# A change to a kernel

A Trainium2 kernel in raw Bass. Each change is traced through the code before it is run; then its result is given, and at the end why.

## The inputs

From the reference program:

~~~python
kernel_name = 'mk_seq_preln_d1_jaxref_r4_5c32e5'
_drawn_inputs = setup_inputs
def setup_inputs(seed: int=0):
    np.random.seed(seed)
    _w = jnp.asarray
    def _L0_attn_setup():
        import jax, jax.numpy as jnp
        import numpy as np
        B, T, D, C = (4, 2048, 256, 64)
        key = jax.random.key(seed)
        k1, k2, k3 = jax.random.split(key, 3)
        out = jax.random.normal(k1, (B, T, D), jnp.float32)
        W_write = jax.random.normal(k2, (D, D), jnp.float32) / np.float32(np.sqrt(D))
        W_read = jax.random.normal(k3, (D, D), jnp.float32) / np.float32(np.sqrt(D))
        decay = jnp.float32(4.6)
        log_alpha = jnp.log(jnp.float32(0.03))
        return {'out': out, 'W_write': W_write, 'W_read': W_read, 'decay': decay, 'log_alpha': log_alpha}
    _L0_attn_in = _L0_attn_setup()
    def _L0_ffn_setup():
        import jax, jax.numpy as jnp
        import numpy as np
        HID = 256
        INTER = 1024
        RDIM = 128
        HEADS = 4
        NUM_EXPERTS = 4096
        NUM_KEYS = 128
        TOPK = 8
        B, T = (2, 512)
        key = jax.random.key(seed)
        ks = jax.random.split(key, 8)
        s = lambda fan_in: 1.0 / np.sqrt(fan_in)
        return {'hidden_states': jax.random.normal(ks[0], (B, T, HID), jnp.float32), 'Wq': jax.random.normal(ks[1], (HEADS * RDIM, HID), jnp.float32) * s(HID), 'keys': jax.random.normal(ks[2], (HEADS, NUM_KEYS, 2, RDIM // 2), jnp.float32) * s(RDIM // 2), 'down_embed': jax.random.normal(ks[3], (NUM_EXPERTS, HID), jnp.float32) * 0.02, 'up_embed': jax.random.normal(ks[4], (NUM_EXPERTS, HID), jnp.float32) * 0.02, 'Wg': jax.random.normal(ks[5], (INTER, HID), jnp.float32) * s(HID), 'Wu': jax.random.normal(ks[6], (INTER, HID), jnp.float32) * s(HID), 'Wd': jax.random.normal(ks[7], (HID, INTER), jnp.float32) * s(INTER)}
    _L0_ffn_in = _L0_ffn_setup()
    _d = {'L0_attn_out': _L0_attn_in['out'], 'L0_attn_W_write': _L0_attn_in['W_write'], 'L0_attn_W_read': _L0_attn_in['W_read'], 'L0_attn_decay': _L0_attn_in['decay'], 'L0_attn_log_alpha': _L0_attn_in['log_alpha'], 'L0_ffn_Wq': _L0_ffn_in['Wq'], 'L0_ffn_keys': _L0_ffn_in['keys'], 'L0_ffn_down_embed': _L0_ffn_in['down_embed'], 'L0_ffn_up_embed': _L0_ffn_in['up_embed'], 'L0_ffn_Wg': _L0_ffn_in['Wg'], 'L0_ffn_Wu': _L0_ffn_in['Wu'], 'L0_ffn_Wd': _L0_ffn_in['Wd']}
    _x0 = _d['L0_attn_out']
    _d['L0_attn_out'] = jax.random.normal(jax.random.fold_in(jax.random.key(seed), 1), (8, 512, 256), dtype=_x0.dtype)
    del _x0
    return _d
def setup_inputs(seed=0):
    import zlib
    import numpy as np
    out = dict(_drawn_inputs(seed))
    spreads = {}
    factors = {'L0_ffn_Wq': 8.0, 'L0_ffn_keys': 8.0, 'L0_ffn_down_embed': 8.0, 'L0_ffn_up_embed': 8.0}
    for name, (base, spread) in spreads.items():
        noise = np.random.default_rng([zlib.crc32(name.encode()), seed]).standard_normal(out[name].shape)
        drawn = base * np.exp(spread * noise) if base else spread * noise
        out[name] = jnp.asarray(drawn.astype(out[name].dtype))
    for name, factor in factors.items():
        out[name] = (out[name] * factor).astype(out[name].dtype)
    return out
~~~

## The kernel

This version passes the check below. Parts that the changes do not touch are left out, as marked.

~~~python
from contextlib import ExitStack
import concourse.bass as bass
from concourse import mybir
ALU = mybir.AluOpType
ACT = mybir.ActivationFunctionType
F32, F16, I32, U32 = mybir.dt.float32, mybir.dt.float16, mybir.dt.int32, mybir.dt.uint32
AX_X = mybir.AxisListType.X
P = 128
NB, T, D = 8, 512, 256
NQ = T // P
KC = D // P
INTER, NIC = 1024, 1024 // P
HEADS, NK, TOPK, HALF = 4, 128, 8, 64
PAIRS = HEADS * TOPK
NE = 4096
# ... lines 16 to 21 stand in the diff
P_SCALE = 2.0 ** 12
ROWS, SCORES, READS, ROWS2 = 1, 4, 5, 6
RSQRT_SEED = 0x5F3759DF
EXPONENT = 0x7F800000
PIECE = 1024
NPIECE = 2 * KC * NE // PIECE
TABLE_AT = 8
RANKS_BEFORE = 6
MAX_SEQ = (1, 5)
SPLITS = {5: range(0, NPIECE // 2), 6: range(NPIECE // 2, NPIECE)}
# ... lines 32 to 38 stand in the diff
        X1_AT = NQ * D + KC * (T + 2) + NQ * D + NQ * T - P * 6 + T + KC * D
        SECOND = X1_AT + NQ * D + 16 * P + 2 * NI * TH + 5 * 4 * D
        arena = ctx.enter_context(nc.sbuf_tensor("arena", [P, ARENA], F32))
        embs = ctx.enter_context(nc.sbuf_tensor("embs", [P, 2 * KC * NE], F32))
# ... lines 43 to 49 stand in the diff
        def sem(name):
            if name not in sems:
                sems[name] = ctx.enter_context(nc.semaphore(name))
            return sems[name]
        class Region:
            def __init__(self, whole, start=0):
                self.whole, self.at = whole, start
            def take(self, n, dt=F32):
                words = n if dt in (F32, I32, U32) else n // 2
                v = self.whole[:, self.at:self.at + words]
                self.at += words
                assert self.at <= self.whole.shape[1], self.at
                return v if dt == F32 else v.bitcast(dt)
        raw_emb = embs[:, :]
        parts = embs[:, :].bitcast(F16).rearrange("p (m s c) -> p m s c", m=NPIECE, s=2)
# ... lines 65 to 67 left out
        def up_w(s, i):
            n = PIECE // D
            return parts[:, NPIECE // 2 + i // n, s, (i % n) * D:(i % n + 1) * D]
        e = Region(embs)
        raw_gu = e.take(2 * KC * INTER)
        raw_wd = e.take(NIC * D)
        kf32 = e.take(KC * 2 * HEADS * NK)
        wq_sb = e.take(8 * D)[0:HALF].rearrange("p (g d) -> p g d", g=8)
        keys_sb = e.take(8 * NK)[0:HALF].rearrange("p (g k) -> p g k", g=8)
        ww_sb = e.take(KC * D).rearrange("p (k d) -> p k d", k=KC)
        wr_sb = e.take(KC * D).rearrange("p (k d) -> p k d", k=KC)
# ... lines 79 to 81 left out
        xin = a.take(NQ * D).rearrange("p (q d) -> p q d", q=NQ)
        xT = a.take(KC * (T + 2)).rearrange("p (k t) -> p k t", k=KC)
        v_sb = a.take(NQ * D).rearrange("p (q d) -> p q d", q=NQ)
        x2n = v_sb
        xhat = arena[:, a.at:a.at + NQ * D].rearrange("p (q d) -> p q d", q=NQ)
        att = [a.take(T - P * s) for s in range(NQ)]
        decay_tab = a.take(T)
        wc = a.take(KC * D).rearrange("p (k d) -> p k d", k=KC)
        x1 = a.take(NQ * D).rearrange("p (q d) -> p q d", q=NQ)
        kf_s = a.take(2 * KC * 2 * HEADS * NK, F16).rearrange("p (s k n) -> p s k n", s=2, k=KC)
        wgu_s = a.take(4 * KC * INTER, F16).rearrange("p (s g k n) -> p s g k n", s=2, g=2, k=KC)
        sim = a.take(NQ * 8 * NK).rearrange("p (q g k) -> p q g k", q=NQ, g=8)
        wd_s = a.take(2 * NIC * D, F16).rearrange("p (s c d) -> p s c d", s=2, c=NIC)
        x1k = a.take(NQ * D).rearrange("p (q d) -> p q d", q=NQ)
        x2s = a.take(2 * KC * T, F16).rearrange("p (s k t) -> p s k t", s=2, k=KC)
        h_s = a.take(2 * NIC * T, F16).rearrange("p (s c t) -> p s c t", s=2, c=NIC)
# ... lines 98 to 103 left out
        a.at = max(a.at, SECOND)
        x1m = a.take(NQ * D).rearrange("p (q d) -> p q d", q=NQ)
        top = a.take(2 * NQ * HEADS * TOPK).rearrange("p (g q h k) -> p g q h k", g=2, q=NQ, h=HEADS)
        topi = a.take(2 * NQ * HEADS * TOPK, U32).rearrange("p (g q h k) -> p g q h k", g=2, q=NQ, h=HEADS)
        comb = a.take(HEADS * 64).rearrange("p (h a b) -> p h a b", h=HEADS, a=TOPK)
        best = a.take(NQ * PAIRS).rearrange("p (q h k) -> p q h k", q=NQ, h=HEADS)
        besti = a.take(NQ * PAIRS, U32)
        rank_of = [a.take(NQ * PAIRS, U32) for _ in range(2)]
        topf = a.take(2 * NQ * HEADS * TOPK).rearrange("p (g c r) -> p g c r", g=2, r=8)
        hit = [a.take(NQ * PAIRS * 8).rearrange("p (g k r) -> p g k r", k=8, r=8) for _ in range(2)]
        hit2 = a.take(NQ * PAIRS * 8).rearrange("p (g k r) -> p g k r", k=8, r=8)
        pick = [v.bitcast(F32) for v in rank_of]
        past = a.take(NQ * PAIRS)
        esub = a.take(NQ * PAIRS)
        esum = a.take(NQ * HEADS)
# ... lines 119 to 133 stand in the diff
        g_s = c.take(2 * 2 * 2 * TH, F16).rearrange("p (n s i t) -> p n s i t", n=2, s=2, i=2)
        res = c.take(2 * 2 * D).rearrange("p (n u d) -> p n u d", n=2, u=2)
        fin = c.take(2 * 2 * D).rearrange("p (n u d) -> p n u d", n=2, u=2)
        assert c.at == SECOND
        def col(n, k=1):
            return scal[:, n:n + k]
        KF, WG, WU, WD_, DN, UP = range(6)
        mx, mxr, pw, rp, ws = (8 * n for n in range(5))
        SIM_OUT, GATE_IN, H_SCALE, MLP_OUT, Z_IN, PROB, EXP_OUT = range(40, 47)
        DEC, LA, NEG, POS, NAB, EXPN, LNN, LOGG, ALPHA = range(48, 57)
        def weight_parts(m):
            return (kf_s[:, m].rearrange("p k n -> p (k n)"), wgu_s[:, m, 0].rearrange("p k n -> p (k n)"),
                    wgu_s[:, m, 1].rearrange("p k n -> p (k n)"), wd_s[:, m].rearrange("p c d -> p (c d)"))
        def after(b, h, n):
            return b + (h + n) // 2, (h + n) % 2
        x_q = x.rearrange("b (q t) d -> b t q d", t=P)
        x1_q = x1_d.rearrange("b (q t) d -> b t q d", t=P)
        def at(v, b):
            return v[bass.ds(b, 1)]
        block = ctx.enter_context(nc.Block())
        @block.sync
        def _(sp):
            def load_x(b):
                sp.dma_start(xin, at(x_q, b).rearrange("o t q d -> (o t) q d")).then_inc(sem("x_in"), 16)
            load_x(0)
# ... lines 159 to 165 stand in the diff
            sp.dma_start(raw_gu[:, 0:KC * INTER], wg).then_inc(sem("mlp_in"), 16)
            sp.dma_start(raw_gu[:, KC * INTER:2 * KC * INTER], wu).then_inc(sem("mlp_in"), 16)
            sp.dma_start(raw_wd, wd).then_inc(sem("mlp_in"), 16)
            def prefetch(b):
                sp.wait_ge(sem("xin_used"), b + 1)
                load_x(b + 1)
            def store_x2(b):
                for n in range(2):
                    sp.wait_ge(sem(f"att_free{n}"), 6 * b + ROWS2)
                sp.dma_start(x2_d[bass.ds(b, 1)].rearrange("o p s k t -> (o p) s k t"), x2s).then_inc(sem("x2_out"), 16)
            def store_rows(b):
                sp.wait_ge(sem("sim_free0"), 6 * b + 6)
                sp.wait_ge(sem("sim_free1"), 5 * b + 5)
                sp.dma_start(at(x1_q, b).rearrange("o t q d -> (o t) q d"), x1m).then_inc(sem("x1_out"), 16)
            def store_table(b):
# ... lines 181 to 188 stand in the diff
                if not first:
                    store_table(b - 1)
                if not last:
                    prefetch(b + 1)
                store_x2(b + 1)
                store_rows(b)
            sp.wait_ge(sem("mlp_lo"), 3)
            sp.wait_ge(sem("kf_lo"), 1)
            sp.wait_ge(sem("decay_tab"), 1)
            sp.wait_ge(sem("wc"), 1)
            for n in range(4):
                sp.dma_start(raw_emb[:, n * LOOK:(n + 1) * LOOK], emb[:, n * LOOK:(n + 1) * LOOK]).then_inc(sem("emb_in"), 16)
            sequence(0, first=True)
            with sp.Fori(1, NB - 2) as b:
                sequence(b)
            sequence(NB - 2, last=True)
            sp.wait_ge(sem("t2_full"), 2 * NB)
# ... lines 206 to 217 stand in the diff
                for q in range(NQ):
                    sp.dma_start(res[(q % 2) * TQ:(q % 2 + 1) * TQ, h, q // 2], rows(x1_d, b, h, q)).then_inc(sem(f"res_in{h}"), 16)
            def store(b, h):
                sp.wait_ge(sem("fin"), 4 * b + 2 * h + 2)
                for q in range(NQ):
                    sp.dma_start(rows(out, b, h, q), fin[(q % 2) * TQ:(q % 2 + 1) * TQ, h, q // 2]).then_inc(sem(f"stored{h}"), 16)
            for h in range(2):
                load_tab(0, h)
                load_tile(0, h)
            store_table(NB - 2)
            store_rows(NB - 1)
            sp.wait_ge(sem("x1_out"), 16 * NB)
            sp.wait_ge(sem("down_full"), 2 * NB)
            sp.wait_ge(sem("emb_lo"), NPIECE)
# ... lines 232 to 238 stand in the diff
                load_tab(b + 1, 0)
                sp.wait_ge(sem("z"), 32 * b + 16)
                load_tile(b + 1, 0)
                sp.wait_ge(sem("a_built"), 8 * b + 8)
                sp.wait_ge(sem("b_built"), 8 * b + 8)
                load_tab(b + 1, 1)
                store(b, 0)
                load_res(b + 1, 0)
                sp.wait_ge(sem("z"), 32 * b + 32)
                load_tile(b + 1, 1)
                store(b, 1)
                load_res(b + 1, 1)
# ... lines 251 to 255 left out
        def _(pe):
            pe.wait_ge(sem("const_in"), 160)
            for ec in range(KC):
                for k in range(KC):
                    last = pe.matmul(bank[0][:, ec * D:(ec + 1) * D], ww_sb[:, k, ec * P:(ec + 1) * P], wr_sb[:, k, :],
# ... lines 261 to 263 left out
            for dc in range(KC):
                for g in range(8):
                    last = pe.matmul(bank[4 + 2 * dc + g // 4][:, (g % 4) * NK:(g % 4 + 1) * NK],
# ... lines 267 to 270 left out
            def transpose_rows(src, b, k, ready, full):
                pe.wait_ge(sem(ready), b + 1)
                for kc in range(KC):
                    bank_free(kc, b, k)
                    for q in range(NQ):
                        last = pe.transpose(bank[kc][:, q * P:(q + 1) * P], src[:, q, kc * P:(kc + 1) * P], ident[:, :])
# ... lines 277 to 279 left out
            def values_scores(b):
# ... lines 281 to 283 left out
                for n in range(2):
                    bank_free(n, b, 1)
                    for q in (2 * n, 2 * n + 1):
                        for k in range(KC):
                            last = pe.matmul(bank[n][:, (q % 2) * D:(q % 2 + 1) * D], xT[:, k, 1 + q * P:1 + (q + 1) * P],
                                             wc[:, k, :], start=(k == 0), stop=(k == KC - 1))
                    last.then_inc(sem("v_full"), 1)
                for s in range(NQ):
                    bank_free(s % 2, b, 2 + s // 2)
                    for k in range(KC):
                        last = pe.matmul(bank[s % 2][:, 0:T - P * s], xT[:, k, s * P:(s + 1) * P], xT[:, k, 1 + s * P:1 + T],
                                         start=(k == 0), stop=(k == KC - 1))
                    last.then_inc(sem("s_full"), 1)
            def reads(b):
                for n in range(2):
                    pe.wait_ge(sem(f"att_free{n}"), 6 * b + SCORES)
                for n in range(2):
                    bank_free(n, b, 4)
                    for q in (2 * n, 2 * n + 1):
                        for s in range(q + 1):
                            last = pe.matmul(bank[n][:, (q % 2) * D:(q % 2 + 1) * D], att[s][:, (q - s) * P:(q - s + 1) * P],
                                             v_sb[:, s, :], start=(s == 0), stop=(s == q))
                    last.then_inc(sem("r_full"), 1)
            def t2(b):
                transpose_rows(x2n, b, 5, "x2n", "t2_full")
            def similarities(b):
                for n in range(2):
                    pe.wait_ge(sem(f"att_free{n}"), 6 * b + ROWS2)
                for q in range(NQ):
                    for n in range(2):
                        pe.wait_ge(sem(f"sim_free{n}"), (6 - n) * b + q)
                        last = three(bank[2 + n][:, :], lambda s, k: x2s[:, s, k, q * P:(q + 1) * P],
                                     lambda s, k: kf_s[:, s, k, n * 512:(n + 1) * 512])
                        last.then_inc(sem("sim_full"), 1)
# ... lines 318 to 326 left out
            def mlp_up(b, c):
                pe.wait_ge(sem(f"mlp_free{c % 2}"), 4 * b + c // 2)
                for g in range(2):
                    last = three(bank[4 + 2 * (c % 2) + g][:, :], lambda s, k: wgu_s[:, s, g, k, c * P:(c + 1) * P],
                                 lambda s, k: x2s[:, s, k])
                last.then_inc(sem("gu_full"), 1)
            def mlp_down(b):
                for n in range(2):
                    pe.wait_ge(sem(f"sim_free{n}"), (6 - n) * b + 5 - n)
                    for q in (2 * n, 2 * n + 1):
                        last = three(bank[2 + n][:, (q % 2) * D:(q % 2 + 1) * D],
# ... lines 338 to 341 left out
            def table_t(b, n, bank_sem, uses):
# ... lines 343 to 345 left out
                for m in range(3):
                    last = pe.transpose(bank[n][:, m * P:(m + 1) * P], table[:, m, :], ident[:, :])
                last.then_inc(sem("tab_full"), 1)
            def z(b, h, s):
                pe.wait_ge(sem(f"z_free{s % 2}"), 16 * b + 8 * h + s // 2)
                if s == 0:
                    pe.wait_ge(sem(f"x2_in{h}"), 16 * b + 16)
                for i in range(2):
                    last = three(bank[2 + s % 2][:, i * TH:(i + 1) * TH], lambda m, k: down_w(m, k, 2 * s + i),
                                 lambda m, k: x2_sb[:, h, m, k, :])
                last.then_inc(sem("z"), 1)
            def scatter(b, h, s):
                c = s // 4
                n = s % 2
                if s % 4 == 0:
# ... lines 361 to 371 stand in the diff
                if s == 0:
                    pe.wait_ge(sem(f"sum_free{h}"), 2 * b)
                for i in range(2):
                    for u in range(2):
                        for m, w in HALVES:
                            last = pe.matmul(bank[4 + 2 * h + u][:, 0:D], g_s[:, s % 2, m, i, u * P:(u + 1) * P],
                                             up_w(w, 2 * s + i), start=(s == 0 and i == 0 and (m, w) == (0, 0)),
                                             stop=(s == NI // 2 - 1 and i == 1 and (m, w) == HALVES[-1]))
                last.then_inc(sem("up"), 1)
            pe.wait_ge(sem("wc"), 1)
            t1(0)
            values_scores(0)
# ... lines 384 to 447 left out
        def _(act):
# ... lines 449 to 457 left out
            copy(wc.rearrange("p k d -> p (k d)"), bank[0][:, :], col(ALPHA)).then_inc(sem("wc"), 1)
# ... lines 459 to 467 left out
            def xT_out(b):
                for k in range(KC):
                    act.wait_ge(sem("t1_full"), 2 * b + k + 1)
                    copy(xT[:, k, 1:1 + T], bank[k][:, :]).then_inc(sem(f"att_free{k}"), 1)
            def v_out(b):
                for n in range(2):
                    act.wait_ge(sem("v_full"), 2 * b + n + 1)
                    copy(v_sb[:, 2 * n:2 * n + 2].rearrange("p q d -> p (q d)"), bank[n][:, :]).then_inc(sem(f"att_free{n}"), 1)
            def x2_hi(b):
                act.wait_ge(sem("x2_out"), 16 * b)
                for k in range(KC):
                    act.wait_ge(sem("t2_full"), 2 * b + k + 1)
                    act.activation(x2s[:, 0, k], bank[k][:, :], ACT.Copy, scale=X_SCALE).then_inc(sem("x2_hi"), 1)
            def sim_out(b, q):
                for n in range(2):
                    act.wait_ge(sem("sim_full"), 8 * b + 2 * q + n + 1)
                    if n == 0 and q == 0:
                        act.wait_ge(sem("topped"), NQ * b)
                    copy(sim[:, q, 4 * n:4 * n + 4].rearrange("p g k -> p (g k)"), bank[2 + n][:, :],
                         col(SIM_OUT)).then_inc(sem(f"sim_free{n}"), 1)
            def silu_gate(b, c):
                act.wait_ge(sem("gu_full"), NIC * b + c + 1)
                act.wait_ge(sem(f"mlp_free{c % 2}"), 4 * b + c // 2)
                act.activation(gate[:, c % 2], bank[4 + 2 * (c % 2)][:, :], ACT.Silu, scale=col(GATE_IN)).then_inc(sem("gate"), 1)
            def h_hi(b, c):
                act.wait_ge(sem(f"mlp_free{c % 2}"), 4 * b + c // 2 + 1)
                act.wait_ge(sem("down_full"), 2 * b)
                copy(h_s[:, 0, c], h32[:, c % 2]).then_inc(sem("h_hi"), 1)
            def exp_scores(b):
                act.wait_ge(sem("esub"), b + 1)
# ... lines 498 to 504 stand in the diff
                               ACT.Copy, scale=P_SCALE).then_inc(sem("tab_hi"), 1)
            normalise(xhat, xin, 0, "ln1", "xhat")
            act.wait_ge(sem("kf_full"), 1)
            for k in range(4):
                copy(kf32[:, k * 512:(k + 1) * 512], bank[4 + k][:, :]).then_inc(sem("kf32"), 1)
            xT_out(0)
            v_out(0)
            act.wait_ge(sem("w_scales"), 1)
            act.wait_ge(sem("kf32"), 4)
            kp, gp, up_, dp = weight_parts(0)
            copy(kp, kf32, col(ws + KF)).then_inc(sem("w_hi"), 1)
            copy(gp, raw_gu[:, 0:KC * INTER], col(ws + WG)).then_inc(sem("w_hi"), 1)
# ... lines 517 to 524 left out
            def sequence(b, first=False, last=False):
                pieces = list(SPLITS.get(b, ())) if isinstance(b, int) else []
# ... lines 527 to 563 left out
                act.wait_ge(sem("scaled"), m + 1)
                copy(parts[:, m, 0], scaled[:, m % 2]).then_inc(sem("emb_hi"), 1)
            def silu_of(b, h, s):
                act.wait_ge(sem("z"), 32 * b + 16 * h + s + 1)
                act.wait_ge(sem(f"s_free{s % 2}"), 16 * b + 8 * h + s // 2)
                act.activation(silu_z[:, s % 2], bank[2 + s % 2][:, :], ACT.Silu, scale=col(Z_IN)).then_inc(sem(f"z_free{s % 2}"), 1)
            def g_hi(b, h, s):
                act.wait_ge(sem(f"s_free{s % 2}"), 16 * b + 8 * h + s // 2 + 1)
                if not (isinstance(b, int) and b == h == s == 0):
                    act.wait_ge(sem("up"), 32 * b + 16 * h + s - 1)
                copy(g_s[:, s % 2, 0].rearrange("p i t -> p (i t)"), g32[:, s % 2]).then_inc(sem("g_hi"), 1)
            def p_out(b, h, s):
# ... lines 576 to 582 stand in the diff
                    n, m = divmod(s + 1, 16)
                    if n <= rest:
                        g_hi(*after(b, h, n), m)
                    n, m = divmod(s + 2, 16)
                    if n <= rest:
                        silu_of(*after(b, h, n), m)
                    if n + 1 <= rest:
                        p_out(*after(b, h, n + 1), m)
                    if table_at == s + 1:
                        exp_scores(NB - 1)
                    if table_at == s:
                        tab_hi(NB - 1, 6)
# ... lines 595 to 620 left out
        def _(dve):
# ... lines 622 to 628 left out
            def split(dst, src, scale, hi):
                return dve.scalar_tensor_tensor(dst, src, scale, hi, ALU.mult, ALU.subtract)
            def step_past():
                dve.sem_inc(sem("dve_steps"), 1)
            def rsqrt(link, step_between=lambda: None):
                link(dve.tensor_scalar(ve, mv[:, :, 1], EPS, None, ALU.add))
                link(dve.tensor_scalar(nh, ve, -0.5, None, ALU.mult))
                link(dve.tensor_scalar(r0.bitcast(I32), ve.bitcast(I32), 1, None, ALU.arith_shift_right))
                link(dve.tensor_scalar(r1.bitcast(I32), r0.bitcast(I32), -1.0, float(RSQRT_SEED), ALU.mult, ALU.add))
                step_between()
                r = r1
                for _ in range(3):
                    link(dve.tensor_tensor(r0, r, r, ALU.mult))
                    link(dve.tensor_tensor(r0, r0, nh, ALU.mult))
                    o = r2 if r is r1 else r1
                    link(dve.scalar_tensor_tensor(o, r0, 1.5, r, ALU.add, ALU.mult))
# ... lines 645 to 654 left out
            def shift(r, done):
                dve.scalar_tensor_tensor(r0, mv[:, :, 0], -1.0, r, ALU.mult, ALU.mult).then_inc(sem(done), 1)
# ... lines 657 to 663 left out
            def masks(b):
# ... lines 665 to 667 left out
                for s in range(NQ):
                    dve.wait_ge(sem("s_full"), NQ * b + s + 1)
                    dve.tensor_tensor(att[s], bank[s % 2][:, 0:T - P * s], decay_tab[:, 0:T - P * s], ALU.mult).then_inc(sem(f"att_free{s % 2}"), 1)
            def add_reads(b):
                dve.wait_ge(sem("xsum"), b + 1)
                dve.wait_ge(sem("x2n"), b)
                dve.wait_ge(sem("x1_kept"), b)
                for n in range(2):
                    dve.wait_ge(sem("r_full"), 2 * b + n + 1)
                    dve.tensor_tensor(x1[:, 2 * n:2 * n + 2].rearrange("p q d -> p (q d)"), bank[n][:, :],
# ... lines 678 to 687 left out
            def x2_lo(b):
                for k in range(KC):
                    dve.wait_ge(sem("x2_hi"), 2 * b + k + 1)
                    split(x2s[:, 1, k], bank[k][:, :], X_SCALE, x2s[:, 0, k]).then_inc(sem(f"att_free{k}"), 1)
            def top8_halves(b, q):
# ... lines 693 to 703 left out
                dve.tensor_tensor(comb, top[:, 0, q, :, :].unsqueeze(3).to_broadcast([P, HEADS, 8, 8]),
                                  top[:, 1, q, :, :].unsqueeze(2).to_broadcast([P, HEADS, 8, 8]), ALU.add).then_inc(sem("top_chain"), 1)
# ... lines 706 to 726 left out
            def ranks(b):
# ... lines 728 to 733 left out
                for g in range(2):
                    dve.tensor_tensor(hit[g], rank_of[g].rearrange("p (g k) -> p g k", k=8).unsqueeze(3).to_broadcast([P, NQ * HEADS, 8, 8]),
                                      rank[:, :].unsqueeze(1).unsqueeze(1).to_broadcast([P, NQ * HEADS, 8, 8]),
                                      ALU.is_equal).then_inc(sem("hit"), 1)
                dve.tensor_copy(topf, topi.rearrange("p g q h r -> p g (q h) r")).then_inc(sem("hit"), 1)
                bq = best.rearrange("p q h k -> p (q h) k")
                dve.tensor_tensor(esub.rearrange("p (g k) -> p g k", k=8), bq, bq[:, :, 0:1].to_broadcast([P, NQ * HEADS, 8]),
                                  ALU.subtract).then_inc(sem("esub"), 1)
            def indices(b):
# ... lines 743 to 745 left out
                dve.tensor_scalar(past, pick[0], float(NI), float(P - 1), ALU.is_ge, ALU.mult).then_inc(sem("past"), 1)
                dve.tensor_scalar(table[:, 0], pick[0], float(NI - 1), None, ALU.min)
                dve.wait_ge(sem("past"), b + 1)
                dve.tensor_tensor(table[:, 1], pick[1], past, ALU.max).then_inc(sem("indices"), 1)
            def softmax(b):
# ... lines 751 to 756 left out
                dve.tensor_tensor(table[:, 2, :].rearrange("p (g k) -> p g k", k=8), e3,
                                  esum.unsqueeze(2).to_broadcast([P, NQ * HEADS, 8]), ALU.mult).then_inc(sem("probs"), 1)
            def hidden(b, c):
                dve.wait_ge(sem("gate"), NIC * b + c + 1)
                dve.wait_ge(sem("h_lo"), NIC * b + max(c - 1, 0))
                dve.scalar_tensor_tensor(h32[:, c % 2], bank[5 + 2 * (c % 2)][:, :], col(H_SCALE), gate[:, c % 2],
                                         ALU.mult, ALU.mult).then_inc(sem(f"mlp_free{c % 2}"), 1)
            def add_mlp(b, half):
                dve.wait_ge(sem("x1_out"), 16 * b)
                dve.wait_ge(sem("x1_kept"), b + 1)
                for q in (2 * half, 2 * half + 1):
                    dve.wait_ge(sem("down_full"), 2 * b + q // 2 + 1)
                    last = dve.scalar_tensor_tensor(x1m[:, q], bank[2 + q // 2][:, (q % 2) * D:(q % 2 + 1) * D], col(MLP_OUT),
                                                    x1k[:, q], ALU.mult, ALU.add)
                last.then_inc(sem(f"sim_free{half}"), 1)
            def tab_lo(b, n):
                dve.wait_ge(sem("tab_hi"), b + 1)
                dve.wait_ge(sem("tab_ij"), b + 1)
                split(tab16[:, 3], bank[n][:, 2 * P:3 * P].rearrange("p (h t) -> p h t", h=2), P_SCALE,
                      tab16[:, 2]).then_inc(sem("tab_lo"), 1)
# ... lines 777 to 780 left out
            dve.tensor_scalar(col(NEG), col(DEC), -1.0, None, ALU.mult).then_inc(sem("scal_chain"), 1)
# ... lines 782 to 788 left out
            dve.scalar_tensor_tensor(col(LOGG), col(POS), -1.0, col(LNN), ALU.mult, ALU.subtract).then_inc(sem("scal_chain"), 1)
            dve.wait_ge(sem("act_scal"), 4)
            dve.tensor_tensor(decay_tab, decay_tab, causal, ALU.mult).then_inc(sem("decay_tab"), 1)
# ... lines 792 to 798 left out
            def scales(first, n, link):
# ... lines 800 to 802 left out
                link(dve.tensor_scalar(col(ws + first, n), col(rp + first, n), W_SCALE, None, ALU.mult))
# ... lines 804 to 806 left out
            link(dve.tensor_scalar(col(SIM_OUT), col(pw + KF), 1.0 / (X_SCALE * W_SCALE), None, ALU.mult))
            link(dve.tensor_scalar(col(GATE_IN), col(pw + WG), 1.0 / (X_SCALE * W_SCALE), None, ALU.mult))
            link(dve.tensor_scalar(col(H_SCALE), col(rp + WG), 1.0 / (8 * X_SCALE * W_SCALE), None, ALU.mult))
            link(dve.tensor_tensor(col(MLP_OUT), col(pw + WG), col(pw + WU), ALU.mult))
            link(dve.scalar_tensor_tensor(col(MLP_OUT), col(MLP_OUT), 8 / W_SCALE, col(pw + WD_), ALU.mult, ALU.mult))
# ... lines 812 to 822 left out
            def look(b, half):
# ... lines 824 to 827 left out
                dve.tensor_reduce(col(58), raw_emb[:, bass.ds((2 * (b - MAX_SEQ[0]) + half) * (LOOK // 2), LOOK // 2)], AX_X, ALU.max,
# ... lines 829 to 831 left out
            def emb_scales():
# ... lines 833 to 835 left out
                link(dve.tensor_scalar(col(Z_IN), col(pw + DN), 1.0 / (X_SCALE * W_SCALE), None, ALU.mult))
                link(dve.tensor_scalar(col(PROB), col(rp + DN), 16 / P_SCALE, None, ALU.mult))
                link(dve.tensor_scalar(col(EXP_OUT), col(pw + DN), 1.0 / 16, None, ALU.mult))
                link(dve.scalar_tensor_tensor(col(EXP_OUT), col(EXP_OUT), 1.0 / W_SCALE, col(pw + UP), ALU.mult, ALU.mult))
                dve.sem_inc(sem("e_scales"), 1)
            def sequence(b, first=False):
# ... lines 842 to 845 left out
                if isinstance(b, int) and b == MAX_SEQ[1]:
# ... lines 847 to 864 left out
                if not isinstance(b, int):
# ... lines 866 to 873 left out
                if not isinstance(b, int):
# ... lines 875 to 901 left out
            def product(b, h, s):
                dve.wait_ge(sem(f"z_free{s % 2}"), 16 * b + 8 * h + s // 2 + 1)
                if not (isinstance(b, int) and b == h == s == 0):
                    dve.wait_ge(sem("g_lo"), 32 * b + 16 * h + s - 1)
                if s == 0:
                    for n in range(2):
                        dve.wait_ge(sem(f"p_free{n}"), 16 * b + 8 * h + 8)
                dve.tensor_tensor(g32[:, s % 2].rearrange("p (i q t) -> p i q t", i=2, q=NQ),
                                  silu_z[:, s % 2].rearrange("p (i q t) -> p i q t", i=2, q=NQ),
                                  p_sb[:, h, 2 * s:2 * s + 2], ALU.mult).then_inc(sem(f"s_free{s % 2}"), 1)
                if s == 15:
                    dve.wait_ge(sem("s_free1"), 16 * b + 8 * h + 8)
                    dve.wait_ge(sem("s_free0"), 16 * b + 8 * h + 8)
                    dve.sem_inc(sem("p_used"), 1)
            def g_lo(b, h, s):
                dve.wait_ge(sem("g_hi"), 32 * b + 16 * h + s + 1)
                dve.tensor_tensor(g_s[:, s % 2, 1].rearrange("p i t -> p (i t)"), g32[:, s % 2],
# ... lines 919 to 950 stand in the diff
                dve.wait_ge(sem(f"stored{h}"), 16 * NQ * b)
                for u in range(2):
                    dve.scalar_tensor_tensor(fin[:, h, u], bank[4 + 2 * h + u][:, 0:D], col(EXP_OUT), res[:, h, u],
                                             ALU.mult, ALU.add).then_inc(sem("fin"), 1)
                dve.wait_ge(sem("fin"), 4 * b + 2 * h + 2)
                dve.sem_inc(sem(f"sum_free{h}"), 2)
            def tile(b, h, rest, table_at=None):
                for s in range(16):
                    n, m = divmod(s + 22, 16)
                    if n <= rest:
                        build_a(*after(b, h, n), m // 4, m % 4)
                    n, m = divmod(s + 1, 16)
# ... lines 963 to 976 left out
            def prev(b, h):
                if h == 1:
                    finish(b, 0)
                elif isinstance(b, int) and b == 0:
# ... lines 981 to 1008 left out
        def _(pool):
            MAX = bass.bass_isa.ReduceOp.max
# ... lines 1011 to 1023 left out
            def keep(b):
# ... lines 1025 to 1029 left out
                pool.tensor_copy(x1k, x1).then_inc(sem("x1_kept"), 1)
# ... lines 1031 to 1033 left out
            def select(b, g):
# ... lines 1035 to 1042 left out
                link(pool.tensor_tensor(hit2, hit[g], topf[:, g].unsqueeze(2).to_broadcast([P, NQ * HEADS, 8, 8]), ALU.mult))
                link(pool.tensor_tensor(hit[g][:, :, :, 0:4], hit2[:, :, :, 0:4], hit2[:, :, :, 4:8], ALU.add))
                link(pool.tensor_tensor(hit2[:, :, :, 0:2], hit[g][:, :, :, 0:2], hit[g][:, :, :, 2:4], ALU.add))
                link(pool.tensor_tensor(pick[g].rearrange("p (g k) -> p g k", k=8), hit2[:, :, :, 0], hit2[:, :, :, 1], ALU.add))
                if g == 1:
                    pool.sem_inc(sem("picks"), 1)
            SEL = 8
            def emb_low(m):
                pool.wait_ge(sem("emb_hi"), m + 1)
                pool.tensor_tensor(parts[:, m, 1], scaled[:, m % 2], parts[:, m, 0], ALU.subtract).then_inc(sem("emb_lo"), 1)
            def sequence(b, last=False):
                pieces = list(SPLITS.get(b, ())) if isinstance(b, int) else []
                keep(b)
                if not last:
# ... lines 1057 to 1066 stand in the diff
                if not last:
                    select(b, 0)
# ... lines 1069 to 1081 stand in the diff
                sequence(b)
            pool.wait_ge(sem("e_max"), 1)
            pool.partition_all_reduce(col(mxr + DN, 2), col(mx + DN, 2), P, MAX).then_inc(sem("e_red"), 1)
            pool.wait_ge(sem("e_red"), 1)
            pool.tensor_copy(col(mxr + UP), col(mxr + DN)).then_inc(sem("e_maxed"), 1)
            for b in range(MAX_SEQ[1], NB):
                sequence(b, last=(b == NB - 1))
            for n in range(2, 6):
                differ_b(0, n // 4, n % 4)
            select(NB - 1, 0)
            differ_b(0, 1, 2)
            select(NB - 1, 1)
            differ_b(0, 1, 3)
            with pool.Fori(1, NB) as b:
                for n in range(8):
                    differ_b(b, n // 4, n % 4)
def kernel(L0_attn_out, L0_attn_W_write, L0_attn_W_read, L0_attn_decay, L0_attn_log_alpha, L0_ffn_Wq,
           L0_ffn_keys, L0_ffn_down_embed, L0_ffn_up_embed, L0_ffn_Wg, L0_ffn_Wu, L0_ffn_Wd):
    import numpy as np
# ... lines 1101 to 1103 left out
    def rows128(w):
        w = np.asarray(w)
        return np.ascontiguousarray(w.reshape(-1, 128, w.shape[1]).transpose(1, 0, 2).reshape(128, -1))
    def one(v):
        return np.ascontiguousarray(np.broadcast_to(np.asarray(v).reshape(1, 1), (128, 1)))
    lane, tok = np.arange(128)[:, None], np.arange(T)[None, :]
    ins = [
        ("x", np.ascontiguousarray(L0_attn_out)),
        ("wwrite", np.ascontiguousarray(L0_attn_W_write)),
        ("wreadT", np.ascontiguousarray(np.asarray(L0_attn_W_read).T)),
        ("decay", one(L0_attn_decay)),
        ("log_alpha", one(L0_attn_log_alpha)),
        ("wq", np.ascontiguousarray(L0_ffn_Wq)),
        ("keys", np.ascontiguousarray(np.asarray(L0_ffn_keys).transpose(3, 2, 0, 1).reshape(HALF, 8, NK))),
        ("emb", np.ascontiguousarray(np.concatenate([rows128(np.asarray(L0_ffn_down_embed).T), rows128(L0_ffn_up_embed)], axis=1))),
        ("wg", rows128(np.asarray(L0_ffn_Wg).T)),
        ("wu", rows128(np.asarray(L0_ffn_Wu).T)),
        ("wd", rows128(np.asarray(L0_ffn_Wd).T)),
        ("ident", np.eye(128, dtype=np.float32)),
        ("diffs", np.maximum(tok - 1 - lane, 0).astype(np.float32)),
# ... lines 1124 to 1130 stand in the diff
    for name, arr in ins:
# ... lines 1132 to 1138 stand in the diff
    r = run_bass_kernel_spmd(nc, [arrays], core_ids=[0])
    return r.results[0]["out_0"]
~~~

## The check

Each version is built for the chip and then run in the instruction-level simulator with its race detector on. The run must end, and the outputs must be finite and agree with the reference within bounds. A version can fail by a data race, a semaphore race, a deadlock, NaN or inf, wrong values, a read of memory that it has not written, or a refusal by the build. The simulator fills memory that was never written with NaN and refuses most reads of bytes that still belong to an earlier tile. The race detector takes semaphore waits and drains, with what follows from them, as order. Queue order serves between TensorE's matmuls and transposes, except in the row-tile case below; on another engine it does not order a compute instruction's write after an earlier compute instruction's read, whatever the distance. It also counts as data races, when nothing orders them, two engines on one PSUM bank and 32-partition quadrant, reads included; two matmuls from different row tiles of one tiling mode into one bank and quadrant; and two Pool instructions in which different Q7 cores both read or both write the same 16 partitions, the cores being counted from each operand's start partition. A wait on an engine's compute instruction covers its earlier compute instructions. Most reads of SBUF or PSUM bytes last written under another tensor's name are refused, padding included.

## Change 1, to the kernel above

~~~diff
--- before.py
+++ after.py
@@ -16,6 +16,7 @@
 NI = NE // P
 TH = T // 2
 TQ = TH // NQ
+TC = TQ // 2
 EPS = 1e-5
 X_SCALE = 2.0 ** 10
 W_SCALE = 2.0 ** 14
@@ -32,7 +33,7 @@
 LOOK = 2 * KC * NE // (MAX_SEQ[1] - MAX_SEQ[0])
 HALVES = ((0, 0), (0, 1), (1, 0))
 def dense_kernel(nc, x, wwrite, wreadT, decay, log_alpha, wq, keys, emb, wg, wu, wd,
-                 ident_d, diffs_d, causal_d, iota_d, rank_d, qmask_d, x2_d, tab_d, x1_d, out):
+                 ident_d, diffs_d, causal_d, iota_d, rank_d, umask_d, x2_d, tab_d, x1_d, out):
     ctx = ExitStack()
     with ctx:
         ARENA = 36520
@@ -43,7 +44,7 @@
         ident = ctx.enter_context(nc.sbuf_tensor("ident", [P, P], F32))
         iota = ctx.enter_context(nc.sbuf_tensor("iota", [P, P], F16))
         rank = ctx.enter_context(nc.sbuf_tensor("rank", [P, TOPK], F32))
-        qmask = ctx.enter_context(nc.sbuf_tensor("qmask", [P, NQ], F32))
+        umask = ctx.enter_context(nc.sbuf_tensor("umask", [P, 2], F32))
         scal = ctx.enter_context(nc.sbuf_tensor("scal", [P, 64], F32))
         bank = [ctx.enter_context(nc.psum_tensor(f"bank{i}", [P, 512], F32)) for i in range(8)]
         sems = {}
@@ -119,15 +120,13 @@
         table = a.take(3 * NQ * PAIRS).rearrange("p (n c) -> p n c", n=3)
         tab16 = a.take(4 * P, F16).rearrange("p (h n t) -> p n h t", h=2, n=4)
         c = Region(arena)
-        a_sb = c.take(2 * 2 * 16 * NQ * NI, F16).rearrange("p (n s t q i) -> p n s t q i", n=2, s=2, t=16, q=NQ)
+        a_sb = c.take(2 * TC * 2 * NI, F16).rearrange("p (n t u i) -> p n t u i", n=2, t=TC, u=2)
         x2_sb = c.take(2 * 2 * KC * TH, F16).rearrange("p (n s k t) -> p n s k t", n=2, s=2, k=KC)
-        tab_sb = c.take(2 * 4 * TQ, F16).rearrange("p (n m t) -> p n m t", n=2, m=4)
-        assert c.at <= X1_AT
-        c.at = X1_AT
-        hit_i = c.take(16 * NI, F16).rearrange("p (t i) -> p t i", t=16)
-        hit_p = c.take(2 * 16 * NI, F16).rearrange("p (s t i) -> p s t i", s=2, t=16)
-        c.at = X1_AT + NQ * D
-        b_sb = c.take(2 * 16 * P, F16).rearrange("p (n t j) -> p n t j", n=2, t=16)
+        tab_sb = c.take(2 * 3 * 2 * TQ, F16).rearrange("p (n m t) -> p n m t", n=2, m=3)
+        hit_i = c.take(TC * NI, F16).rearrange("p (t i) -> p t i", t=TC)
+        b_sb = c.take(2 * TC * P, F16).rearrange("p (n t j) -> p n t j", n=2, t=TC)
+        assert c.at <= X1_AT + NQ * D + 16 * P
+        c.at = X1_AT + NQ * D + 16 * P
         p_sb = c.take(2 * NI * TH).rearrange("p (n i q t) -> p n i q t", n=2, i=NI, q=NQ)
         silu_z = c.take(2 * 2 * TH).rearrange("p (n t) -> p n t", n=2)
         g32 = c.take(2 * 2 * TH).rearrange("p (n t) -> p n t", n=2)
@@ -159,7 +158,7 @@
             for dst, src in ((ident[:, :], ident_d), (ww_sb, wwrite.rearrange("(k p) d -> p k d", p=P)),
                              (wr_sb, wreadT.rearrange("(k p) d -> p k d", p=P)), (diffs, diffs_d), (causal, causal_d),
                              (col(DEC), decay), (col(LA), log_alpha), (iota[:, :], iota_d), (rank[:, :], rank_d),
-                             (qmask[:, :], qmask_d)):
+                             (umask[:, :], umask_d)):
                 sp.dma_start(dst, src).then_inc(sem("const_in"), 16)
             sp.dma_start(wq_sb, wq.rearrange("(g n) d -> n g d", n=HALF)).then_inc(sem("wq_in"), 16)
             sp.dma_start(keys_sb, keys).then_inc(sem("wq_in"), 16)
@@ -181,8 +180,9 @@
                 sp.wait_ge(sem("tab_ij"), b + 1)
                 sp.wait_ge(sem("tab_lo"), b + 1)
                 for h in range(2):
-                    sp.dma_start(tab_d[bass.ds(b, 1), h].rearrange("o p n t -> (o p) n t"),
-                                 tab16[:, :, h]).then_inc(sem("tab_out"), 16)
+                    for v in range(2):
+                        sp.dma_start(tab_d[bass.ds(b, 1), h, :, :, v * TQ:(v + 1) * TQ].rearrange("o p n t -> (o p) n t"),
+                                     tab16[v * 64:(v + 1) * 64, :, h]).then_inc(sem("tab_out"), 16)
             prefetch(0)
             store_x2(0)
             def sequence(b, first=False, last=False):
@@ -206,12 +206,17 @@
             for n in range(2):
                 sp.wait_ge(sem(f"att_free{n}"), 6 * NB)
             sp.wait_ge(sem("x2_out"), 16 * NB)
-            sp.wait_ge(sem("tab_out"), 2 * 16 * (NB - 2))
+            sp.wait_ge(sem("tab_out"), 64 * (NB - 2))
             def load_tile(b, h):
                 src = x2_d[bass.ds(b, 1)].rearrange("o p s k (q t) -> (o p) (s k q) t", q=NQ)[:, :, h * TQ:(h + 1) * TQ]
                 sp.dma_start(x2_sb[:, h].rearrange("p s k (q t) -> p (s k q) t", q=NQ), src).then_inc(sem(f"x2_in{h}"), 16)
             def load_tab(b, h):
-                sp.dma_start(tab_sb[:, h], tab_d[bass.ds(b, 1), h].rearrange("o p n t -> (o p) n t")).then_inc(sem(f"tab_in{h}"), 16)
+                for u in range(2):
+                    rows_u = tab_d[bass.ds(b, 1), h, u * PAIRS:(u + 1) * PAIRS].rearrange("o p n t -> (o p) n t")
+                    for part in range(2):
+                        to = (2 * u + part) * PAIRS
+                        sp.dma_start(tab_sb[to:to + PAIRS, h, 0:2], rows_u[:, 0:2]).then_inc(sem(f"tab_in{h}"), 16)
+                        sp.dma_start(tab_sb[to:to + PAIRS, h, 2:3], rows_u[:, 2 + part:3 + part]).then_inc(sem(f"tab_in{h}"), 16)
             def rows(v, b, h, q):
                 return v[bass.ds(b, 1), q * P + h * TQ:q * P + (h + 1) * TQ].rearrange("o t d -> (o t) d")
             def load_res(b, h):
@@ -232,7 +237,7 @@
             for h in range(2):
                 load_res(0, h)
             store_table(NB - 1)
-            sp.wait_ge(sem("tab_out"), 2 * 16 * NB)
+            sp.wait_ge(sem("tab_out"), 64 * NB)
             with sp.Fori(0, NB - 1) as b:
                 sp.wait_ge(sem("a_built"), 8 * b + 4)
                 sp.wait_ge(sem("b_built"), 8 * b + 4)
@@ -361,11 +366,9 @@
                     pe.wait_ge(sem("a_built"), 8 * b + 4 * h + c + 1)
                     pe.wait_ge(sem("b_built"), 8 * b + 4 * h + c + 1)
                 pe.wait_ge(sem(f"p_free{s % 2}"), 16 * b + 8 * h + s // 2)
-                for t in range(4):
-                    for m in range(2):
-                        last = pe.matmul(bank[n][:, t * P:(t + 1) * P], b_sb[:, c % 2, 4 * (s % 4) + t, :],
-                                         a_sb[:, c % 2, m, 4 * (s % 4) + t].rearrange("p q i -> p (q i)"),
-                                         start=(m == 0), stop=(m == 1))
+                for t in range(8):
+                    last = pe.matmul(bank[n][:, t * 2 * NI:(t + 1) * 2 * NI], b_sb[:, c % 2, 8 * (s % 4) + t, :],
+                                     a_sb[:, c % 2, 8 * (s % 4) + t].rearrange("p u i -> p (u i)"), start=True, stop=True)
                 last.then_inc(sem("p_full"), 1)
             def up(b, h, s):
                 pe.wait_ge(sem("g_lo"), 32 * b + 16 * h + s + 1)
@@ -498,7 +501,7 @@
                 act.activation(esub, esub, ACT.Exp).then_inc(sem("exped"), 1)
             def tab_hi(b, n):
                 act.wait_ge(sem("tab_full"), b + 1)
-                act.wait_ge(sem("tab_out"), 32 * b)
+                act.wait_ge(sem("tab_out"), 64 * b)
                 act.activation(tab16[:, 0:2], bank[n][:, 0:2 * P].rearrange("p (n h t) -> p n h t", n=2, h=2),
                                ACT.Copy).then_inc(sem("tab_ij"), 1)
                 act.activation(tab16[:, 2], bank[n][:, 2 * P:3 * P].rearrange("p (h t) -> p h t", h=2),
@@ -576,7 +579,8 @@
                 act.wait_ge(sem("p_full"), 32 * b + 16 * h + s + 1)
                 if s == 0 and not (isinstance(b, int) and b == h == 0):
                     act.wait_ge(sem("p_used"), 2 * b + h - 1)
-                act.activation(p_sb[:, h, :, :, 4 * s:4 * s + 4], bank[s % 2][:, :].rearrange("p (t q i) -> p i q t", t=4, q=NQ),
+                v, t = s // 8, 8 * (s % 8)
+                act.activation(p_sb[:, h, :, 2 * v:2 * v + 2, t:t + 8], bank[s % 2][:, :].rearrange("p (t u i) -> p i u t", t=8, u=2),
                                ACT.Copy, scale=col(PROB)).then_inc(sem(f"p_free{s % 2}"), 1)
             def tile(b, h, rest, table_at=None):
                 for s in range(16):
@@ -919,32 +923,30 @@
                                   g_s[:, s % 2, 0].rearrange("p i t -> p (i t)"), ALU.subtract).then_inc(sem("g_lo"), 1)
             def build_a(b, h, c, step):
                 tab = tab_sb[:, h]
-                t0 = 16 * c
+                t0 = TC * c
+                n = 8 * b + 4 * h + c
                 if isinstance(b, int) and b == h == c == step == 0:
                     dve.wait_ge(sem("t2_full"), 2 * NB)
                     dve.wait_ge(sem("x1_kept"), NB)
                 if step == 0:
-                    dve.wait_ge(sem(f"tab_in{h}"), 16 * b + 16)
-                    dve.wait_ge(sem("hit_p"), 2 * (8 * b + 4 * h + c))
-                    dve.tensor_tensor(hit_i, iota[:, 0:NI].unsqueeze(1).to_broadcast([P, 16, NI]),
-                                      tab[:, 0, t0:t0 + 16].unsqueeze(2).to_broadcast([P, 16, NI]), ALU.is_equal).then_inc(sem("hit_i"), 1)
+                    dve.wait_ge(sem(f"tab_in{h}"), 128 * b + 128)
+                    dve.wait_ge(sem("a_built"), n)
+                    dve.tensor_tensor(hit_i, iota[:, 0:NI].unsqueeze(1).to_broadcast([P, TC, NI]),
+                                      tab[:, 0, t0:t0 + TC].unsqueeze(2).to_broadcast([P, TC, NI]), ALU.is_equal).then_inc(sem("hit_i"), 1)
                 elif step == 1:
-                    dve.wait_ge(sem("hit_i"), 8 * b + 4 * h + c + 1)
-                    dve.wait_ge(sem("a_built"), 8 * b + 4 * h + c)
-                    for m in range(2):
-                        dve.tensor_tensor(hit_p[:, m], hit_i, tab[:, 2 + m, t0:t0 + 16].unsqueeze(2).to_broadcast([P, 16, NI]),
-                                          ALU.mult).then_inc(sem("hit_p"), 1)
+                    dve.wait_ge(sem("hit_i"), n + 1)
+                    dve.tensor_tensor(hit_i, hit_i, tab[:, 2, t0:t0 + TC].unsqueeze(2).to_broadcast([P, TC, NI]),
+                                      ALU.mult).then_inc(sem("hit_p"), 1)
+                elif step == 2:
+                    dve.wait_ge(sem("hit_p"), n + 1)
+                    if not (isinstance(b, int) and b == 0 and h == 0 and c < 2):
+                        dve.wait_ge(sem("p_full"), 4 * (n - 1))
+                    for u in range(2):
+                        last = dve.tensor_scalar(a_sb[:, c % 2, :, u, :], hit_i, umask[:, u:u + 1], None, ALU.mult)
+                    last.then_inc(sem("a_built"), 1)
                 else:
-                    m = step - 2
-                    dve.wait_ge(sem("hit_p"), 2 * (8 * b + 4 * h + c + 1))
-                    if m == 0 and not (isinstance(b, int) and b == 0 and h == 0 and c < 2):
-                        dve.wait_ge(sem("p_full"), 4 * (8 * b + 4 * h + c - 1))
-                    for q in range(NQ):
-                        last = dve.tensor_scalar(a_sb[:, c % 2, m, :, q, :], hit_p[:, m], qmask[:, q:q + 1], None, ALU.mult)
-                    if m == 1:
-                        last.then_inc(sem("a_built"), 1)
-                        dve.wait_ge(sem("b_differ"), 8 * b + 4 * h + c + 1)
-                        dve.tensor_scalar(b_sb[:, c % 2], b_sb[:, c % 2], 0.0, None, ALU.is_equal).then_inc(sem("b_built"), 1)
+                    dve.wait_ge(sem("b_differ"), n + 1)
+                    dve.tensor_scalar(b_sb[:, c % 2], b_sb[:, c % 2], 0.0, None, ALU.is_equal).then_inc(sem("b_built"), 1)
             def finish(b, h):
                 dve.wait_ge(sem("up"), 32 * b + 16 * h + 16)
                 dve.wait_ge(sem(f"res_in{h}"), 16 * NQ * b + 16 * NQ)
@@ -1057,10 +1059,9 @@
                     residual(b + 1)
                 else:
                     differ_b(0, 0, 0)
+                    differ_b(0, 0, 1)
                 for c in range(NIC):
                     h_lo(b, c)
-                    if last and c == 2:
-                        differ_b(0, 0, 1)
                     for _ in range({0: 4, 2: 1, 3: 1, NIC - 1: 2}.get(c, 0)):
                         if pieces:
                             emb_low(pieces.pop(0))
@@ -1069,13 +1070,13 @@
                     select(b, 1)
             def differ_b(b, h, c):
                 if c == 0:
-                    pool.wait_ge(sem(f"tab_in{h}"), 16 * b + 16)
+                    pool.wait_ge(sem(f"tab_in{h}"), 128 * b + 128)
                 if isinstance(b, int) and b == 0 and h == 0 and c < 2:
                     pool.wait_ge(sem("sim_full"), 8 * NB)
                 else:
                     pool.wait_ge(sem("p_full"), 4 * (8 * b + 4 * h + c - 1))
-                pool.tensor_tensor(b_sb[:, c % 2], iota[:, :].unsqueeze(1).to_broadcast([P, 16, P]),
-                                   tab_sb[:, h, 1, 16 * c:16 * c + 16].unsqueeze(2).to_broadcast([P, 16, P]),
+                pool.tensor_tensor(b_sb[:, c % 2], iota[:, :].unsqueeze(1).to_broadcast([P, TC, P]),
+                                   tab_sb[:, h, 1, TC * c:TC * c + TC].unsqueeze(2).to_broadcast([P, TC, P]),
                                    ALU.subtract).then_inc(sem("b_differ"), 1)
             sequence(0)
             with pool.Fori(1, MAX_SEQ[1]) as b:
@@ -1124,7 +1125,7 @@
         ("causal", (tok > lane).astype(np.float32)),
         ("iota", np.ascontiguousarray(np.broadcast_to(np.arange(128), (128, 128))).astype(np.float16)),
         ("rank", np.ascontiguousarray(np.broadcast_to(np.arange(8), (128, 8))).astype(np.float32)),
-        ("qmask", (lane // PAIRS == np.arange(NQ)[None, :]).astype(np.float32)),
+        ("umask", (lane // (2 * PAIRS) == np.arange(2)[None, :]).astype(np.float32)),
     ]
     nc = bacc.Bacc("TRN2", target_bir_lowering=False, num_devices=1)
     arrays, args = {}, []
@@ -1132,7 +1133,7 @@
         arrays[f"in_{name}"] = arr
         args.append(nc.dram_tensor(f"in_{name}", arr.shape, mb.dt.from_np(arr.dtype), kind="ExternalInput").ap())
     args.append(nc.dram_tensor("x2_parts", [NB, P, 2, KC, T], F16, kind="Internal").ap())
-    args.append(nc.dram_tensor("pick_tables", [NB, 2, P, 4, TQ], F16, kind="Internal").ap())
+    args.append(nc.dram_tensor("pick_tables", [NB, 2, 2 * PAIRS, 4, 2 * TQ], F16, kind="Internal").ap())
     args.append(nc.dram_tensor("x1_rows", [NB, T, D], F32, kind="Internal").ap())
     args.append(nc.dram_tensor("out_0", [NB, T, D], F32, kind="ExternalOutput").ap())
     dense_kernel(nc, *args)
~~~

### Trace

1. The diff in order.
- `TC = 32` is new, and `qmask` [P, 4] becomes `umask` [P, 2].
- The second-phase overlay of `arena` (`a_sb`, `tab_sb`, `hit_i`, `b_sb`) is laid out anew. `hit_p` the buffer is gone; the semaphore stays.
- `store_table` issues four DMAs, so `tab_out` grows by 64 per table. `load_tab` issues eight, so `tab_in{h}` grows by 128.
- `scatter` does 8 single matmuls of 64 columns into `bank[n]`, and `p_out` reads them with a new map.
- `build_a` has new steps and counts.
- Pool moves `differ_b(0, 0, 1)` up beside `differ_b(0, 0, 0)`, and both use TC.
- `umask` data and the `pick_tables` shape change.

2. Does the overlay fit? X1_AT = 1024+1028+1024+1280+512+512 = 5380 words. `a_sb` takes 4096 halves, words 0..2048. `x2_sb` is 2048..3072, `tab_sb` 3072..3456, `hit_i` 3456..3968 and `b_sb` 3968..8064. The assert limit is 5380+1024+2048 = 8452, so it holds. From 8452, `p_sb` ends at 24836 and the five 1024-word buffers end at 29956, which equals SECOND. The other assert holds as well.

3. Do the table bytes arrive right? `tab16` partitions are (q, pair). Rows `v * 64:(v + 1) * 64` hold q = 2v+u and go to row u*32+pair, column v*64+t: source and destination are both [64, 4, 64]. `load_tab` puts row group u on partitions (2u+part)*32, with `rows_u[:, 2 + part:3 + part]` choosing hi or lo as m=2. All 128 partitions and all three m are written. `umask` is `lane // 64 == u`, which fits. The matmul then sums 64 lanes for each u, hi and lo together.

4. `p_out`: for s=0, v=0 and t=0; for s=7, t=56; for s=8, v=1 and t=0; for s=15, t=56. It writes q = 2v+u. `scatter` takes column 8*(s%4)+t of chunk s//4, so 32c+8(s%4)+t = 8s+t. Both agree. Eight outputs of 64 fp32 fill one bank exactly, each group closed by one matmul, so the clearing of has_written bits harms nothing.

5. DMA counts. `store_table` gives 2*2*16 = 64; the waits are `64 * (NB - 2)` = 384, `64 * NB` = 512 and `64 * b` in `tab_hi`. `load_tab` gives 2*2*2*16 = 128, and DVE and Pool wait `128 * b + 128`. Each is the full sum of what has been issued, and the reload for b+1 follows `a_built` and `b_built`, hence all reads of `tab_sb`. No partial count can stand in.

6. `build_a` chains, n = 0, 1, 63. Step 0 waits `a_built` ≥ n, so step 2 of n-1 has read `hit_i`. Step 1 waits `hit_i` ≥ n+1 and works in place. Step 2 waits `hit_p` ≥ n+1, one increment per chunk now, and `p_full` ≥ 4(n-1), which ends chunk n-2 in that slot. For n=63 that is 248. Step 3 waits `b_differ` ≥ n+1. PE waits for both builds. The operands are f16 in SBUF with an fp32 pointer scalar, which VectorE can take.

7. What did the moved buffers cover before? `xin` 0..1024, `xT` ..2052, `v_sb`/`x2n` ..3076, `att` 3076..4356 with `xhat` at 3076..4100, `decay_tab` ..4868, `wc` ..5380, `x1` 5380..6404, `kf_s` ..8452 (taking `a` to start at word 0, its start being left out; the X1_AT formula agrees). The loads into `x2_sb` and `tab_sb` follow `att_free{n}` ≥ 48, i.e. x2_lo(7), behind t2(7), reads(7) and the masks. `a_sb` and `hit_i` are written after DVE waits `t2_full` ≥ 16, with xsum already awaited in `add_reads`. These are ordered.

8. `b_sb` used to start at X1_AT + 1024 = 6404, over `kf_s` alone. Now slot 0 is 3968..6016 and slot 1 is 6016..8064. Slot 0 takes `x1` words 5380..6016 and slot 1 takes 6016..6404. Who still reads `x1` when Pool writes it? The readers are DVE statistics and the x2n normalisation, upstream of t2(7), and `pool.tensor_copy(x1k, x1).then_inc(sem("x1_kept"), 1)` in `keep(7)`.

9. Is that copy ordered before the write? Pool's last sequence is `keep(b)`, then `differ_b(0, 0, 0)` and `differ_b(0, 0, 1)`. The waits between are `tab_in0` ≥ 128 and `sim_full` ≥ 64. Queue order on Pool does not serve the check for a compute instruction's write after an earlier compute instruction's read, so one of these must follow `x1_kept` = 8.

10. Trace `sim_full` = 64: similarities(7) needs `att_free{n}` ≥ 48 and `sim_free` up to 45 and 38. `att_free` comes from xT_out, v_out, two masks, add_reads and x2_lo. add_reads(7) waits only `x1_kept` ≥ b = 7, which is keep(6). The printed wait for 8 in the main sequence is in add_mlp(7), `x1_kept` ≥ b+1, whose additions wait for mlp_down(7), which comes after the similarities and needs h_lo(7), itself behind both differ_b on Pool.

11. Trace `tab_in0` = 128: SP issues it after store_rows(6), `t2_full` 16, `att_free` 48, `x2_out` 128 and `tab_out` 384. store_rows(6) reaches add_mlp(6), hence `x1_kept` 7. None reaches 8. DVE does guard its own start with `dve.wait_ge(sem("x1_kept"), NB)`, but Pool has no such line in `differ_b`. Lines 1025-1029 sit before the copy; lines 1031-1033 are left out and a wait there cannot be excluded, though nothing printed shows one.

12. Deadlock from moving `differ_b(0, 0, 1)`? It waits for the same `sim_full` and `tab_in0` values as its neighbour just before it, which already stood ahead of every h_lo(7). Nothing new is held. The later differ_b(0, 0, 2) waits `p_full` ≥ 4, as it did.

13. Forecast: values, counts and space come out consistent. The one fault is write-after-read on Pool between keep(7)'s read of `x1` and differ_b(0, 0, 0)'s write of `b_sb` slot 0 over words 5380..6016, with slot 1 likewise. The race detector should report it first, unless an unseen line waits on `x1_kept`.

Verdict before the run: it fails with a data race (chance of passing: 17 in 100).

### Result

The version failed with a data race.

~~~text
RaceCondition: Single-core race (core 0)
WRITE(arena) without proper synchronization with prior op READ(arena) which is Pool instruction #158, but this WRITE is only synchronized with Pool instructions through #157.
Prior Instruction I-9796 :  PL TensorCopy out=[dt.float32@arena_set+18692:[[36520, 128], [1, 1024]]] in=[dt.float32@arena_set+5380:[[36520, 128], [1, 1024]]]  update:S[x1_kept]++1
Current Instruction I-9799 :  PL TensorTensor wait:S[sim_full]>=64 out=[dt.float16@arena_set+7936:[[73040, 128], [1, 4096]]] in=[dt.float16@iota_set:[[128, 128], [0, 32], [1, 128]], dt.float16@arena_set+6272:[[73040, 128], [1, 32], [0, 128]]] op=AluOpType.subtract  update:S[b_differ]++1
~~~

## Trying a fix

Steps 8 to 11 found this. Pool #158, the `x1k` copy (I-9796), reads `x1` at word 5380. I-9799 writes 4096 halves from half 7936, words 3968..6016: `b_sb` slot 0 in `differ_b(0, 0, 0)`. The write is synchronized with Pool only through #157; both early slots need `x1_kept` at `NB`.

~~~diff
--- before.py
+++ after.py
@@ -1073,4 +1073,5 @@
                     pool.wait_ge(sem(f"tab_in{h}"), 128 * b + 128)
                 if isinstance(b, int) and b == 0 and h == 0 and c < 2:
+                    pool.wait_ge(sem("x1_kept"), NB)
                     pool.wait_ge(sem("sim_full"), 8 * NB)
                 else:
~~~

`keep(7)` stands earlier in Pool's own stream and makes `x1_kept` 8, so the new wait ends without help from a later instruction and puts the copy's read before both slot writes. `sim_full` still covers the PE readers of `att`, `wc` and `kf_s`. No count or address changes. The remaining risk is a second race or wrong values that the first message hid, in the new table layout or among left-out users of the overlaid words. Chance of passing: 86 in 100.

The patched version passed the check.

The run confirms that the check passes with this one wait; the patched version was not run on a chip. The patch removes the reported race and leaves layout, counts and values as the change has them. It gives up only the freedom of the first two `b_sb` builds to start before the `x1k` copy has completed. The wait stands in the branch `c < 2`, so slot 1 has it too, and the printed code shows no other place to mend.

## Why change 1 failed

The deciding rule is the check's: outside TensorE, queue order does not order a compute instruction's write after an earlier compute instruction's read, so Pool needs the order of a semaphore wait or a drain even behind its own copy. In the passing kernel `b_sb` began at word 6404, past `x1`. What lay on `x1` then was `hit_i` and `hit_p`, written by DVE behind its own `x1_kept` wait.

On a chip, likely only the checker objects. Both arena operands start at partition 0, so each Q7 core rewrites only partitions it read itself, and the Trainium skill's GPSIMD page says a core starts the next instruction once its share of the previous one is finished.

The trace in hindsight. The forecast was right, by the reported cause. Steps 8 to 11 decided it, and they hold: the word map put `b_sb` over `x1`, and the wait chains stopped at `x1_kept` 7. Step 11 left open a wait among the omitted lines after the copy; the message settles that none orders the pair. Step 8's other readers of `x1` and step 10's order of `h_lo` against the down projection rest partly on omitted lines. Step 12 is wrong in one detail: `differ_b` waits on `tab_in{h}` only at `c == 0`, so `differ_b(0, 0, 1)` issues no such wait and merely stands behind its neighbour's in Pool's stream; that there is no deadlock still follows. The pass of the patched version, with one added wait, fits the trace's view that layout, counts and values are sound.

To carry over. When an overlay buffer moves onto words that another tensor used, list the last readers and writers of those words, including those on the writing engine itself, and find for each a semaphore wait or a drain that orders it, directly or through what follows from it, before the new write. A guard on a different engine's first overlay write does not by itself cover this one.
